# A change to a kernel

A Trainium2 kernel in raw Bass. Each change is traced through the code before it is run; then its result is given, and at the end why.

## The inputs

From the reference program:

~~~python
kernel_name = 'mk_adj_resnorm_d1_adj_256_d23f6e'
_drawn_inputs = setup_inputs
def setup_inputs(seed: int = 0):
    np.random.seed(seed)
    _w = jnp.asarray
    def _rec_inputs():
        import jax
        import jax.numpy as jnp
        _gk = jax.random.key(seed)
        x = -0.0002928 + 1 * jax.random.normal(jax.random.fold_in(_gk, 1), (16, 1024, 256), jnp.float32)
        _a = jax.random.bernoulli(jax.random.fold_in(_gk, 2), 0.03125, (1024, 1024))
        _a = jnp.logical_or(_a, jnp.swapaxes(_a, -1, -2))
        _a = jnp.logical_or(_a, jnp.eye(1024, dtype=bool))
        adj = _a.astype(jnp.int32)
        return x, adj
    x, adj = _rec_inputs()
    def _L0_gnn_setup():
        import jax, jax.numpy as jnp
        import numpy as np
        ALPHA = 0.2
        NEG_INF = -9000000000000000.0
        def _gat(inp, adj_mask, W, a):
            h = jnp.matmul(inp, W)
            F_ = h.shape[-1]
            f1 = jnp.matmul(h, a[:F_, 0])
            f2 = jnp.matmul(h, a[F_:, 0])
            e = jax.nn.leaky_relu(f1[:, :, None] + f2[:, None, :], ALPHA)
            if adj_mask is not None:
                e = jnp.where(adj_mask[None, :, :] > 0, e, NEG_INF)
            att = jax.nn.softmax(e, axis=2)
            h_prime = jnp.einsum('bij,bjf->bif', att, h)
            return jax.nn.elu(h_prime)
        key = jax.random.key(seed)
        ks = jax.random.split(key, 10)
        B, N, Fin, H, O = (16, 1024, 256, 512, 256)
        def xavier(k, shape):
            fan_in, fan_out = (shape[0], shape[-1])
            bound = 1.414 * np.sqrt(6.0 / (fan_in + fan_out))
            return jax.random.uniform(k, shape, jnp.float32, -bound, bound)
        return {'x': jax.random.normal(ks[0], (B, N, Fin), jnp.float32), 'adj': jax.random.randint(ks[1], (N, N), 0, 2, jnp.int32), 'mlp1_w': xavier(ks[2], (Fin, H)), 'mlp1_b': jnp.zeros((H,), jnp.float32), 'mlp2_w': xavier(ks[3], (H, O)), 'mlp2_b': jnp.zeros((O,), jnp.float32), 'W_fc': xavier(ks[4], (H, H)), 'a_fc': xavier(ks[5], (2 * H, 1)), 'W_hand': xavier(ks[6], (O, O)), 'a_hand': xavier(ks[7], (2 * O, 1))}
    _L0_gnn_all = _L0_gnn_setup()
    _L0_gnn_in = {k: v for k, v in _L0_gnn_all.items() if k in ('mlp1_w', 'mlp1_b', 'mlp2_w', 'mlp2_b', 'W_fc', 'a_fc', 'W_hand', 'a_hand', )}
    del _L0_gnn_all
    return {
        "x": x,
        "adj": adj,
        "L0_gnn_mlp1_w": _L0_gnn_in["mlp1_w"],
        "L0_gnn_mlp1_b": _L0_gnn_in["mlp1_b"],
        "L0_gnn_mlp2_w": _L0_gnn_in["mlp2_w"],
        "L0_gnn_mlp2_b": _L0_gnn_in["mlp2_b"],
        "L0_gnn_W_fc": _L0_gnn_in["W_fc"],
        "L0_gnn_a_fc": _L0_gnn_in["a_fc"],
        "L0_gnn_W_hand": _L0_gnn_in["W_hand"],
        "L0_gnn_a_hand": _L0_gnn_in["a_hand"],
    }
def setup_inputs(seed=0):
    import zlib
    import numpy as np
    out = dict(_drawn_inputs(seed))
    spreads = {'L0_gnn_mlp1_b': (0.0, 0.1), 'L0_gnn_mlp2_b': (0.0, 0.1)}
    factors = {}
    for name, (base, spread) in spreads.items():
        noise = np.random.default_rng([zlib.crc32(name.encode()), seed]).standard_normal(out[name].shape)
        drawn = base * np.exp(spread * noise) if base else spread * noise
        out[name] = jnp.asarray(drawn.astype(out[name].dtype))
    for name, factor in factors.items():
        out[name] = (out[name] * factor).astype(out[name].dtype)
    return out
~~~

## The kernel

This version passes the check below. Parts that the changes do not touch are left out, as marked.

~~~python
from contextlib import ExitStack
import concourse.bass as bass
from concourse import mybir
F32 = mybir.dt.float32
F32R = mybir.dt.float32r
BF16 = mybir.dt.bfloat16
I32 = mybir.dt.int32
U8 = mybir.dt.uint8
ALU = mybir.AluOpType
ACT = mybir.ActivationFunctionType
AX = mybir.AxisListType
ALL_MAX = bass.bass_isa.ReduceOp.max
P = 128
BANK = 512
# ... lines 15 to 21 left out
ATT2_BANKS = ((3, 0, 4, 5), (1, 2, 6, 7))
XT_BANKS = ((1, 2), (3, 0))
MLP1_BANKS = ((1, 2, 6, 7), (3, 0, 4, 5))
# ... lines 25 to 69 stand in the diff
    O = w2.shape[1]
    KI, KH, KO, NT = FI // P, H // P, O // P, N // P
    NH = N // BANK
    TH = NT // NH
    ONES = 2
    assert FI == O and NH == 2 and KH == 4 and KO == 2 and KI == 2 and NT == 8 and NB >= 3
    with ExitStack() as ctx:
        def sb(name, shape, dt):
            return ctx.enter_context(nc.sbuf_tensor(name, shape, dt))
        def sem(name):
            return ctx.enter_context(nc.semaphore(name))
        w1_sb = sb("w1_sb", [P, KI, H], F32)
# ... lines 82 to 90 left out
        ident = sb("ident", [P, P], F32)
# ... lines 92 to 99 left out
        act2_t = sb("act2_t", [P, KO, N], F32)
        act2 = sb("act2", [P, NT, O], F32)
        h2_hi = sb("h2_hi", [P, NT, O + ONES], F32R)
        h2_lo = sb("h2_lo", [P, NT, O], F32R)
        y = sb("y", [P, NH, TH, O], F32)
# ... lines 105 to 108 left out
        rsum1 = sb("rsum1", [P, BANK], F32)
        ratio = sb("ratio", [P, N], F32)
        alpha = sb("alpha", [P, N], F32)
# ... lines 112 to 118 stand in the diff
        keys2 = sb("keys2", [P, NT, 2], F32)
        top1 = sb("top1", [P, 1], F32)
        top1_all = sb("top1_all", [P, 1], F32)
# ... lines 122 to 130 left out
        lone = sb("lone", [P, NT], F32)
        best = sb("best", [P, NT], F32)
        top2 = sb("top2", [P, NT], F32)
# ... lines 134 to 144 stand in the diff
        x_loaded = [sem("x_loaded0"), sem("x_loaded1")]
        y_loaded = [sem("y_loaded0"), sem("y_loaded1")]
        y_stored = [sem("y_stored0"), sem("y_stored1")]
        zeroed, consts, ident_set = sem("zeroed"), sem("consts"), sem("ident_set")
        a_used, keys_set, ones_set = sem("a_used"), sem("keys_set"), sem("ones_set")
        adj_seen, adj_turned, adj_used = sem("adj_seen"), sem("adj_turned"), sem("adj_used")
        xt_done, mlp1_done, keys1_done, h_done = sem("xt_done"), sem("mlp1_done"), sem("keys1_done"), sem("h_done")
        sum1_done, mlp2_done = sem("sum1_done"), sem("mlp2_done")
        res_done, h2_done, keys2_done = sem("res_done"), sem("h2_done"), sem("keys2_done")
        gap_spread, row_done = sem("gap_spread"), sem("row_done")
        p1_used, p2_used = sem("p1_used"), sem("p2_used")
        xt_ready, act1_ready = sem("xt_ready"), sem("act1_ready")
        h_hi_ready, h_ready = sem("h_hi_ready"), sem("h_ready")
        keys1_read, top1_ready, top1_shared = sem("keys1_read"), sem("top1_ready"), sem("top1_shared")
        gap_ready, exp_ready, ratio_ready = sem("gap_ready"), sem("exp_ready"), sem("ratio_ready")
# ... lines 160 to 167 stand in the diff
            sem("keys2_read"), sem("low2_ready"), sem("low2_shared"), sem("pos_ready"))
# ... lines 169 to 176 stand in the diff
            def __init__(self, eng, b):
                self.eng, self.b, self.times = eng, b, {}
            def __call__(self, per, n, ahead=0):
                if isinstance(self.b, int):
                    return (self.b + ahead) * per + n
# ... lines 182 to 221 stand in the diff
            return slice(n * P, (n + 1) * P)
        x_v = x.rearrange("b (h t p) f -> b h p t f", p=P, t=TH)
        out_v = out.rearrange("b (h t p) f -> b h p t f", p=P, t=TH)
# ... lines 225 to 227 left out
        a2_rows = u1[:, 0:1, :]
        a_junk = e1[:, 0, :]
        block = ctx.enter_context(nc.Block())
        @block.sync
        def _(sp):
# ... lines 233 to 241 left out
            sp.dma_start(a2_rows[:, 0, :], a2_row[0:1, :].to_broadcast([P, 2 * O])).then_inc(a_loaded, 16)
# ... lines 243 to 246 left out
            def load_x(T, b, ahead):
                for h in range(NH):
# ... lines 249 to 251 left out
                    sp.dma_start(x_in[:], x_v[b + ahead, h]).then_inc(x_loaded[h], 16)
# ... lines 253 to 257 left out
            def store_y(T, b, h):
                sp.wait_ge(y_ready, T(2, h + 1, -1))
# ... lines 260 to 278 left out
            for h in range(NH):
                sp.wait_ge(y_stored[h], 16 * NB)
        @block.gpsimd
        def _(pool):
            pool.memset(ident[:], 0.0).then_inc(zeroed, 1)
# ... lines 284 to 288 left out
            def top(T, ahead):
                pool.wait_ge(top1_ready, T(1, 1, ahead))
# ... lines 291 to 296 left out
            def deviation(T, h):
                pool.wait_ge(var_ready, T(2, h + 1, -1))
                pool.tensor_tensor(rstd[:], var_eps[:], neg_half[:], ALU.pow).then_inc(rstd_ready, 1)
# ... lines 300 to 316 left out
        def _(pe):
            def turn_x(T, ahead, h):
                pe.wait_ge(x_loaded[h], T(16, 16, ahead))
                for k in range(KI):
                    for t in range(TH):
                        last = pe.transpose(ps[:, XT_BANKS[h][k], block_of(t)], x_in[:, t, block_of(k)], ident[:])
                    last.then_inc(xt_done, 1)
            def mlp1(T, ahead, h):
                pe.wait_ge(xt_ready, T(4, 2 * h + 2, ahead))
                for f in range(KH):
                    for k in range(KI):
                        last = pe.matmul(ps[:, MLP1_BANKS[h][f], :], w1_sb[:, k, block_of(f)], x_t[:, k, nodes(h)],
                                         start=(k == 0), stop=(k == KI - 1))
                    last.then_inc(mlp1_done, 1)
            def keys(src, v, n, bank, done):
                for t in range(NT):
                    for k in range(n):
                        last = pe.matmul(ps[:, bank, 2 * t:2 * t + 2], src[:, k, block_of(t)], v[:, k, :],
                                         start=(k == 0), stop=(k == n - 1))
                last.then_inc(done, 1)
            def spread(col, bank, done):
                for t in range(NT):
                    last = pe.matmul(ps[:, bank + t // TH, block_of(t % TH)], col[:, t:t + 1].to_broadcast([P, P]),
                                     ident[:], start=True, stop=True)
                last.then_inc(done, 1)
            def h_tile(T, ahead, t):
                if t >= len(ROLL_BANKS):
                    pe.wait_ge(h_ready, T(8, t - 3, ahead))
                for k in range(KH):
                    last = pe.matmul(ps[:, ROLL_BANKS[t % 4], :], act1[:, k, block_of(t)], wf_sb[:, k, :],
                                     start=(k == 0), stop=(k == KH - 1))
                last.then_inc(h_done, 1)
            def attend1(T, h):
                for j in range(NT):
                    if j == 2 + 3 * h:
                        pe.wait_ge(p1_summed, T(16, 8 * h + 8))
                        if h == 1:
                            pe.wait_ge(normed, T(8, 1))
                        pe.matmul(ps[:, SUM_BANK[h], :], ones[:], p_sum[:], start=True, stop=True).then_inc(sum1_done, 1)
# ... lines 356 to 358 left out
                    for f in range(KH):
# ... lines 360 to 362 left out
                        last = pe.matmul(acc, h_lo[:, j, block_of(f)], p_hi[:, j, :], start=False, stop=(j == NT - 1))
                    last.then_inc(p1_used, 1)
            def attend2(T, h):
                for j in range(NT):
                    pe.wait_ge(p2_ready, T(16, 8 * h + j + 1, -1))
                    for q in range(TH):
# ... lines 369 to 371 left out
                        last = pe.matmul(ps[:, ATT2_BANKS[h][q], 0:O], p_hi[:, j, block_of(q)], h2_lo[:, j, :],
                                         start=False, stop=(j == NT - 1))
                    last.then_inc(p2_used, 1)
            def mlp2(T, h):
                pe.wait_ge(post_done, T(8, 4 * h + 4))
                for o in range(KO):
                    for k in range(KH):
                        last = pe.matmul(ps[:, MLP2_BANKS[h][o], :], w2_sb[:, k, block_of(o)], act1[:, k, nodes(h)],
                                         start=(k == 0), stop=(k == KH - 1))
                    last.then_inc(mlp2_done, 1)
            def iteration(b, second=True, nxt=True):
# ... lines 383 to 390 left out
                if second:
                    pe.wait_ge(h2_ready, T(4, 4, -1))
                    pe.wait_ge(rsum_ready, T(2, 2))
                    pe.wait_ge(normed, T(8, 6))
# ... lines 395 to 399 left out
                if nxt:
                    if second:
                        pe.wait_ge(att2_read, T(8, 2, -1))
# ... lines 403 to 406 left out
                if nxt:
                    mlp1(T, 1, 0)
                    if second:
                        pe.wait_ge(att2_read, T(8, 4, -1))
                    mlp1(T, 1, 1)
                if second:
                    if nxt:
                        pe.wait_ge(act1_ready, T(8, 4, 1))
                    attend2(T, 1)
                if nxt:
                    pe.wait_ge(act1_ready, T(8, 8, 1))
                elif second:
                    pe.wait_ge(att2_read, T(8, 4, -1))
                for n in range(4):
                    for t in (2 * n, 2 * n + 1):
                        for o in range(KO):
                            at = (t % 2) * O + o * P
                            last = pe.transpose(ps[:, ROLL_BANKS[n], at:at + P], act2_t[:, o, block_of(t)], ident[:])
                    last.then_inc(res_done, 1)
                for n in range(4):
                    pe.wait_ge(res_ready, T(4, n + 1))
                    for t in (2 * n, 2 * n + 1):
                        for k in range(KO):
                            last = pe.matmul(ps[:, ROLL_BANKS[n], (t % 2) * O:(t % 2 + 1) * O],
                                             act2_t[:, k, block_of(t)], wh_sb[:, k, :],
                                             start=(k == 0), stop=(k == KO - 1))
                    last.then_inc(h2_done, 1)
                if second:
                    pe.wait_ge(att2_read, T(8, 6, -1))
                keys(act2_t, v2_sb, KO, KEY2_BANK, keys2_done)
                if nxt:
                    keys(act1, v1_sb, KH, KEY1_BANK, keys1_done)
                    for t in range(2):
                        pe.wait_ge(h2_ready, T(4, t + 1))
                        h_tile(T, 1, t)
                    pe.wait_ge(gap_ready, T(1, 1, 1))
                    pe.wait_ge(keys2_read, T(1, 1))
                    spread(gap, ROW_A, gap_spread)
                if second:
                    pe.wait_ge(att2_read, T(8, 8, -1))
                pe.wait_ge(pos_ready, T(1, 1))
                spread(key_pos, ROW_B, row_done)
                if nxt:
                    for t in range(2, NT):
                        if t < 4:
                            pe.wait_ge(h2_ready, T(4, t + 1))
                        h_tile(T, 1, t)
                    pe.wait_ge(ratio_ready, T(2, 2, 1))
                pe.wait_ge(cols_ready, T(1, 1))
                spread(alpha_col, ROW_A, row_done)
                spread(beta_col, ROW_B, row_done)
            pe.wait_ge(ident_set, 1)
            pe.wait_ge(consts, 4)
            for t in range(NT):
                pe.wait_ge(adj_seen, 2 * (t + 1))
                for h in range(NH):
                    if t >= 2:
                        pe.wait_ge(adj_used, 2 * (t - 1) + h - 1)
                    for j in range(TH):
                        last = pe.transpose(ps[:, 4 * (t % 2) + h, block_of(j)],
                                            stage_f[:, t % 2, block_of(h * TH + j)], ident[:])
                    last.then_inc(adj_turned, 1)
# ... lines 469 to 486 left out
            with pe.Fori(1, NB - 1) as b:
                iteration(b)
            iteration(NB - 1, nxt=False)
            T = Turn(pe, NB)
            pe.wait_ge(rows_ready, 4 * NB)
            pe.wait_ge(h2_ready, 4 * NB)
# ... lines 493 to 495 left out
        def _(act):
            act.wait_ge(consts, 4)
            for t in range(NT):
# ... lines 499 to 535 stand in the diff
                        act.activation(act2_t[:, n, nodes(h)], ps[:, MLP2_BANKS[h][n], :], ACT.Relu,
                                       bias=b2_sb[:, n:n + 1]).then_inc(act2_ready, 1)
                    elif kind == "residual":
                        act.wait_ge(res_done, T(4, n + 1))
                        if n == 0 and not first_turn:
                            act.wait_ge(moments_ready, T(8, 8, -1))
# ... lines 542 to 548 stand in the diff
                                       ACT.Copy).then_inc(h2_hi_ready, 1)
                    elif kind == "spread2":
                        act.wait_ge(row_done, T(3, 3))
                        for half in range(NH):
                            act.activation(alpha[:, nodes(half)], ps[:, ROW_A + half, :], ACT.Copy)\
# ... lines 554 to 560 stand in the diff
                        elif n == 0:
                            act.wait_ge(p2_ready, T(16, 8, -1))
                        if n >= 3:
# ... lines 564 to 592 stand in the diff
        def _(dve):
            dve.memset(ones[:], 1.0).then_inc(consts, 1)
            dve.memset(neg_one[:], -1.0).then_inc(consts, 1)
            dve.memset(p_sum[:], 0.0).then_inc(consts, 1)
            dve.memset(rsum2[:], 0.0).then_inc(consts, 1)
            dve.wait_ge(a_loaded, 48)
            dve.wait_ge(w_loaded, 96)
            for k in range(KH):
                for s in range(2):
                    if k + s:
                        dve.wait_ge(keys_set, 2 * k + s)
                    dve.tensor_tensor_reduce(out=a_junk, in0=wf_sb[:, k, :], in1=a_rows[:, s, :], scale=1.0,
                                             scalar=0.0, op0=ALU.mult, op1=ALU.add,
                                             accum_out=v1_sb[:, k, s:s + 1]).then_inc(keys_set, 1)
            for k in range(KO):
                for s in range(2):
                    dve.wait_ge(keys_set, 2 * KH + 2 * k + s)
# ... lines 610 to 626 left out
            for h in range(NH):
                dve.wait_ge(adj_turned, 2 * (NT - 1) + h + 1)
                dve.tensor_scalar(hidden[:, h * TH:(h + 1) * TH, block_of(NT - 1)],
                                  ps[:, 4 * ((NT - 1) % 2) + h, :].rearrange("p (j i) -> p j i", j=TH),
                                  0.5, None, ALU.is_lt).then_inc(adj_used, 1)
            def run(steps, T, link_base):
                links = 0
                def link(ins, alone=False):
                    nonlocal links
                    ins.then_inc(dve_link, 1)
                    links += 1
# ... lines 638 to 645 stand in the diff
                    elif kind == "keys1":
                        dve.wait_ge(keys1_done, T(1, 1, 1))
                        link(dve.tensor_copy(keys1[:].rearrange("p t s -> p (t s)"), ps[:, KEY1_BANK, 0:2 * NT]))
                        dve.tensor_reduce(top1[:], keys1[:, :, 1], AX.X, ALU.max).then_inc(top1_ready, 1)
                    elif kind == "gap1":
                        dve.wait_ge(top1_shared, T(1, 1, 1))
                        dve.tensor_scalar(neg_top[:, 0:1], top1_all[:], -1.0, None, ALU.mult)
# ... lines 653 to 659 stand in the diff
                            dve.wait_ge(ratio_ready, T(2, 2, 1))
                        if n >= 3:
                            dve.wait_ge(p1_summed, T(16, 8 * h + n - 2, ahead))
                        elif h == 1:
# ... lines 664 to 670 stand in the diff
                                          ALU.subtract).then_inc(p1_ready, 1)
                        if n == 0:
                            before = T(2, h, ahead)
                            if not isinstance(before, int) or before > 0:
                                dve.wait_ge(sum1_done, before)
                            ins = dve.tensor_copy(p_sum[:], p_full[:, n % 3, :])
                        else:
# ... lines 678 to 703 stand in the diff
                                          h2_hi[:, 2 * n:2 * n + 2, 0:O].bitcast(F32),
                                          ALU.subtract).then_inc(h2_ready, 1)
                    elif kind == "keys2":
                        dve.wait_ge(keys2_done, T(1, 1))
                        dve.tensor_copy(keys2[:].rearrange("p t s -> p (t s)"), ps[:, KEY2_BANK, 0:2 * NT])\
                           .then_inc(keys2_read, 1)
                        dve.wait_ge(keys2_read, T(1, 1))
                        link(dve.tensor_scalar(neg_key[:], keys2[:, :, 1], -1.0, None, ALU.mult))
                        link(dve.tensor_scalar(slope_key[:], keys2[:, :, 1], SLOPE, None, ALU.mult))
                        dve.tensor_reduce(low2[:], neg_key[:], AX.X, ALU.max).then_inc(low2_ready, 1)
                        link(dve.tensor_scalar(best[:], keys2[:, :, 0], SLOPE, None, ALU.mult))
                    elif kind == "lift2":
# ... lines 716 to 719 left out
                    elif kind == "seen2":
# ... lines 721 to 725 left out
                        dve.tensor_tensor_reduce(out=junk[:], in0=adj_sb[:, n, :],
                                                 in1=ps[:, ROW_B:ROW_B + 2, :].rearrange("p a b -> p (a b)"),
                                                 scale=1.0, scalar=0.0, op0=ALU.mult, op1=ALU.max,
                                                 accum_out=seen[:, n:n + 1]).then_inc(seen_set, 1)
                    elif kind == "rows2":
                        dve.wait_ge(seen_set, T(8, 8))
                        dve.tensor_scalar(lone[:], seen[:], 0.5, NEG_INF, ALU.is_lt, ALU.mult)
                        link(dve.tensor_scalar(best[:], seen[:], lift[:], None, ALU.subtract))
                        link(dve.tensor_tensor(best[:], best[:], keys2[:, :, 0], ALU.add))
                        link(dve.scalar_tensor_tensor(top2[:], best[:], SLOPE, best[:], ALU.mult, ALU.max))
                        link(dve.tensor_tensor(top2[:], top2[:], lone[:], ALU.add))
# ... lines 737 to 743 stand in the diff
                        link(dve.scalar_tensor_tensor(p_full[:, n % 3, :], alpha[:, nodes(h)], keys2[:, n, 1:2],
# ... lines 745 to 791 stand in the diff
    import numpy as np
    import concourse.bacc as bacc
# ... lines 794 to 796 left out
    for name in NAMES:
        a = np.ascontiguousarray(inputs[name])
        arrays[name + "_dram"] = a
        args.append(nc.dram_tensor(name + "_dram", a.shape, mybir.dt.from_np(a.dtype), kind="ExternalInput").ap())
# ... lines 801 to 804 left out
~~~

## The check

Each version is built for the chip and then run in the instruction-level simulator with its race detector on. The run must end, and the outputs must be finite and agree with the reference within bounds. A version can fail by a data race, a semaphore race, a deadlock, NaN or inf, wrong values, a read of memory that it has not written, or a refusal by the build. The simulator fills memory that was never written with NaN and refuses most reads of bytes that still belong to an earlier tile.

## Change 1, to the kernel above

~~~diff
--- before.py
+++ after.py
@@ -25,45 +25,64 @@
 ROLL_BANKS = (3, 0, 4, 5)
 KEY2_BANK, KEY1_BANK = 1, 2
 ROW_A, ROW_B = 1, 6
-def pipelined(first, second, half, n):
-    steps = [(first, half, 0)]
-    for j in range(n):
-        if j + 1 < n:
-            steps.append((first, half, j + 1))
-        steps.append((second, half, j))
+ITEMS = 4
+TILES = 8
+def unit1(h, n, t):
+    return [(t, "full1", h, n), (t + 0.8, "hi1", h, n), (t + 1.7, "lo1", h, n)]
+def unit2(h, n, t):
+    return [(t, "slope2", h, n), (t + 1.0, "top2", h, n), (t + 2.5, "exp2", h, n), (t + 3.3, "hi2", h, n),
+            (t + 4.2, "lo2", h, n)]
+def after1(h, n, t):
+    return [(t, "norm1", h, n), (t + 0.8, "low1", h, n), (t + 1.6, "elu1", h, n), (t + 2.4, "elu_elu1", h, n),
+            (t + 3.2, "add1", h, n)]
+def after2(h, n, t):
+    return [(t, "rsum2", h, n), (t + 0.4, "part2", h, n), (t + 1.5, "elu2", h, n), (t + 2.2, "elu_elu2", h, n),
+            (t + 3.0, "add2", h, n)]
+def layer_norm(h, t):
+    return [(t, "var2", h, 0), (t + 2.0, "shift2", h, 0), (t + 2.5, "scale2", h, 0)]
+def next_graph(t_xt, t_relu, t_keys, t_h):
+    steps = [(t_xt[h] + 0.6 * k, "xt", h, k) for h in range(2) for k in range(2)]
+    steps += [(t_relu + 1.8 * (ITEMS * h + f), "relu1", h, f) for h in range(2) for f in range(ITEMS)]
+    steps += [(t_keys, "keys1", 0, 0), (t_keys + 2, "gap1", 0, 0), (t_keys + 2.5, "exp1", 0, 0),
+              (t_h + 9.5, "ratio1", 0, 0)]
+    steps += [(t_h + 3.5 * (n + 1) + (3.5 if n > 1 else 0), "hi_h", 0, n) for n in range(TILES)]
+    steps += [(t_h + 3.5 * (n + 1) + (3.5 if n > 1 else 0) + 0.7, "lo_h", 0, n) for n in range(TILES)]
+    for n in range(TILES):
+        steps += unit1(0, n, t_h + 10.5 + 2.4 * n)
     return steps
-def merged(main, other):
-    out, k = [], 0
-    for n, step in enumerate(main):
-        out.append(step)
-        while k < len(other) and (k + 1) * len(main) <= (n + 1) * len(other):
-            out.append(other[k])
-            k += 1
-    return out + other[k:]
-def staged(kinds, half, n):
-    out = []
-    for turn in range(n + len(kinds) - 1):
-        for s, kind in reversed(list(enumerate(kinds))):
-            if 0 <= turn - s < n:
-                out.append((kind, half, turn - s))
-    return out
-POST = ("normalise1", "clamp1", "residual1")
-FINAL = ("normalise2", "clamp2", "residual2")
-def plan_attention(nj, second):
-    steps = [("sum1", 0, 0)] + pipelined("weigh1", "split1", 1, nj)
+def timetable(second, nxt):
+    steps = [(6.5, "rsum1", 0, 0), (34.0, "rsum1", 1, 0)]
+    for n in range(TILES):
+        steps += unit1(1, n, 2.6 * n + 1.8)
+    for n in range(ITEMS):
+        steps += after1(0, n, 22.5 + 4.0 * n) + after1(1, n, 43.5 + 2.2 * n)
+    steps += [(50.5 + 0.6 * n, "relu2", 0, n) for n in range(2)] + [(68.3 + 0.6 * n, "relu2", 1, n) for n in range(2)]
+    steps += [(94.5 + 0.6 * n, "residual", 0, n) for n in range(ITEMS)]
+    steps += [(97.0 + 1.8 * n, "hi_h2", 0, n) for n in range(ITEMS)]
+    steps += [(97.7 + 1.8 * n, "lo_h2", 0, n) for n in range(ITEMS)]
+    steps += [(105.8, "keys2", 0, 0), (108.5, "lift2", 0, 0), (141.0, "rows2", 0, 0), (153.0, "spread2", 0, 0)]
+    steps += [(128.5 + 1.5 * n, "seen2", 0, n) for n in range(TILES)]
     if second:
-        steps += merged(pipelined("weigh2", "split2", 0, nj), staged(POST, 0, 4) + [("sum1", 1, 0)])
-        steps += staged(POST, 1, 4)[:6] + [("relu2", 0, 0), ("relu2", 0, 1)] + staged(POST, 1, 4)[6:]
-        steps += merged(pipelined("weigh2", "split2", 1, nj), staged(FINAL, 0, 4))
-        steps += [("scale2", 0, 0)]
-    else:
-        steps += staged(POST, 0, 4) + [("sum1", 1, 0)] + staged(POST, 1, 4)
-        steps += [("relu2", 0, 0), ("relu2", 0, 1)]
-    return steps
+        for n in range(TILES):
+            steps += unit2(0, n, 20.8 + 2.6 * n) + unit2(1, n, 52.5 + 3.2 * n)
+        for n in range(ITEMS):
+            steps += after2(0, n, 60.6 + 4.5 * n) + after2(1, n, 93.3 + 2.4 * n)
+        steps += layer_norm(0, 78.5) + layer_norm(1, 104.5)
+    if nxt:
+        steps += next_graph((61.0, 69.2), 70.5, 116.8, 117.0)
+    return sorted(steps)
+def front_table():
+    return sorted(next_graph((0.0, 2.0), 4.0, 19.0, 20.0))
+def last_table():
+    steps = []
+    for n in range(TILES):
+        steps += unit2(0, n, 2.6 * n) + unit2(1, n, 26.0 + 2.6 * n)
+    for n in range(ITEMS):
+        steps += after2(0, n, 26.2 + 4.0 * n) + after2(1, n, 60.0 + 3.0 * n)
+    return sorted(steps + layer_norm(0, 46.0) + layer_norm(1, 80.0))
+LINKS = {"top2": 1, "add1": 1, "rsum2": 1, "add2": 4, "keys1": 1, "keys2": 3, "rows2": 5}
 def links_of(steps):
-    each = {"weigh2": 1, "residual1": 1, "normalise2": 1, "residual2": 4, "keys1": 1, "keys2": 3,
-            "rows2": 5}
-    return sum(each.get(kind, 0) for kind, _, _ in steps)
+    return sum(LINKS.get(kind, 0) for _, kind, _, _ in steps)
 def build(nc, x, adj, w1, b1, w2, b2, wf, af, wh, ah, out):
     NB, N, FI = x.shape
     H = w1.shape[1]
@@ -112,7 +131,7 @@
         beta = sb("beta", [P, N], F32)
         u1 = sb("u1", [P, 2, BANK], F32)
         e1 = sb("e1", [P, 2, BANK], F32)
-        u2 = sb("u2", [P, 3, O], F32)
+        u2 = sb("u2", [P, 2, O], F32)
         e2 = sb("e2", [P, 2, O], F32)
         junk = sb("junk", [P, N], U8)
         keys1 = sb("keys1", [P, NT, 2], F32)
@@ -134,11 +153,12 @@
         alpha_col = sb("alpha_col", [P, NT], F32)
         beta_col = sb("beta_col", [P, NT], F32)
         slope_key = sb("slope_key", [P, NT], F32)
-        rsum2 = sb("rsum2", [P, 2], F32)
+        rsum2 = sb("rsum2", [P, 2, 2], F32)
         stats = sb("stats", [P, 2, 6], F32)
         moments = sb("moments", [P, TH, 2], F32)
         var_eps = sb("var_eps", [P, TH], F32)
         rstd = sb("rstd", [P, TH], F32)
+        shift = sb("shift", [P, TH], F32)
         ps = ctx.enter_context(nc.psum_tensor("ps", [P, 8, BANK], F32))
         w_loaded, a_loaded = sem("w_loaded"), sem("a_loaded")
         adj_loaded = [sem("adj_loaded0"), sem("adj_loaded1")]
@@ -160,8 +180,8 @@
         p1_full, p1_hi, p1_ready = sem("p1_full"), sem("p1_hi"), sem("p1_ready")
         waited_pool, waited_dve = sem("waited_pool"), sem("waited_dve")
         rsum_ready, p1_summed, seen_set = sem("rsum_ready"), sem("p1_summed"), sem("seen_set")
-        normed, e1_ready, clamped1, e1_done, post_done = (
-            sem("normed"), sem("e1_ready"), sem("clamped1"), sem("e1_done"), sem("post_done"))
+        normed, e1_low, e1_exp, e1_done, post_done = (
+            sem("normed"), sem("e1_low"), sem("e1_exp"), sem("e1_done"), sem("post_done"))
         act2_ready, res_ready, h2_hi_ready, h2_ready = (
             sem("act2_ready"), sem("res_ready"), sem("h2_hi_ready"), sem("h2_ready"))
         keys2_read, low2_ready, low2_shared, pos_ready = (
@@ -169,8 +189,9 @@
         cols_ready, rows_ready = sem("cols_ready"), sem("rows_ready")
         p2_slope, p2_masked, p2_full, p2_hi, p2_ready = (
             sem("p2_slope"), sem("p2_masked"), sem("p2_full"), sem("p2_hi"), sem("p2_ready"))
-        part2_ready, e2_ready, att2_read, e2_done, moments_ready = (
-            sem("part2_ready"), sem("e2_ready"), sem("att2_read"), sem("e2_done"), sem("moments_ready"))
+        rsum2_ready, e2_low, e2_exp, att2_read, e2_done, moments_ready, shift_ready = (
+            sem("rsum2_ready"), sem("e2_low"), sem("e2_exp"), sem("att2_read"), sem("e2_done"),
+            sem("moments_ready"), sem("shift_ready"))
         var_ready, rstd_ready, y_ready, dve_link = (
             sem("var_ready"), sem("rstd_ready"), sem("y_ready"), sem("dve_link"))
         class Turn:
@@ -182,40 +203,8 @@
                 if per not in self.times:
                     self.times[per] = self.eng.snap(self.b * per)
                 return self.times[per] + (ahead * per + n)
-        STEADY = plan_attention(NT, True)
-        NEXT_A = [("split_xt", 0, 0), ("split_xt", 0, 1), ("relu2", 1, 0), ("relu2", 1, 1),
-                  ("split_xt", 1, 0), ("split_xt", 1, 1)]
-        NEXT_A += [("relu1", h, f) for h in range(NH) for f in range(KH)]
-        def tail_plan(second, nxt):
-            steps = (NEXT_A if nxt else [("relu2", 1, 0), ("relu2", 1, 1)])
-            steps = steps + (staged(FINAL, 1, 4) + [("scale2", 1, 0)] if second else [])
-            steps += [("residual", 0, n) for n in range(4)] + [("store_h2", 0, n) for n in range(4)]
-            steps += [("keys2", 0, 0)]
-            if nxt:
-                steps += [("keys1", 0, 0), ("store_h", 0, 0), ("store_h", 0, 1), ("gap1", 0, 0)]
-                steps += [("lift2", 0, 0), ("store_h", 0, 2), ("store_h", 0, 3)]
-                seen_steps = [("seen2", 0, t) for t in range(NT)]
-                more = [("store_h", 0, t) for t in range(4, NT)]
-                steps += merged(seen_steps, more) + [("rows2", 0, 0)]
-                steps += pipelined("weigh1", "split1", 0, NT)[:8]
-                steps += [("spread2", 0, 0)]
-                steps += pipelined("weigh1", "split1", 0, NT)[8:]
-            else:
-                steps += [("lift2", 0, 0)] + [("seen2", 0, t) for t in range(NT)]
-                steps += [("rows2", 0, 0), ("spread2", 0, 0)]
-            return steps
-        FRONT = [("split_xt", h, k) for h in range(NH) for k in range(KI)]
-        FRONT += [("relu1", h, f) for h in range(NH) for f in range(KH)]
-        FRONT += [("keys1", 0, 0)] + [("store_h", 0, t) for t in range(2)] + [("gap1", 0, 0)]
-        FRONT += [("store_h", 0, t) for t in range(2, NT)] + pipelined("weigh1", "split1", 0, NT)
-        LAST = pipelined("weigh2", "split2", 0, NT)
-        LAST += merged(pipelined("weigh2", "split2", 1, NT), staged(FINAL, 0, 4))
-        LAST += [("scale2", 0, 0)] + staged(FINAL, 1, 4) + [("scale2", 1, 0)]
-        def whole(second, nxt):
-            return plan_attention(NT, second) + tail_plan(second, nxt)
-        LINKS_FRONT = links_of(FRONT)
-        LINKS_FIRST = links_of(whole(False, True))
-        LINKS = links_of(whole(True, True))
+        FRONT, FIRST, STEADY = front_table(), timetable(False, True), timetable(True, True)
+        FINISH, LAST = timetable(True, False), last_table()
         def nodes(h):
             return slice(h * BANK, (h + 1) * BANK)
         def block_of(n):
@@ -499,37 +488,40 @@
                 act.activation(h2_hi[:, t, O:O + ONES], ones[:, 0:ONES], ACT.Copy).then_inc(ones_set, 1)
             act.wait_ge(w_loaded, 96)
             def run(steps, T):
-                for kind, h, n in steps:
-                    if kind == "split_xt":
+                for _, kind, h, n in steps:
+                    if kind == "xt":
                         act.wait_ge(xt_done, T(4, 2 * h + n + 1, 1))
                         act.activation(x_t[:, n, nodes(h)], ps[:, XT_BANKS[h][n], :], ACT.Copy).then_inc(xt_ready, 1)
                     elif kind == "relu1":
                         act.wait_ge(mlp1_done, T(8, 4 * h + n + 1, 1))
                         act.activation(act1[:, n, nodes(h)], ps[:, MLP1_BANKS[h][n], :], ACT.Relu,
                                        bias=b1_sb[:, n:n + 1]).then_inc(act1_ready, 1)
-                    elif kind == "store_h":
+                    elif kind == "hi_h":
                         act.wait_ge(h_done, T(8, n + 1, 1))
                         act.activation(h_hi[:, n, :], ps[:, ROLL_BANKS[n % 4], :], ACT.Copy).then_inc(h_hi_ready, 1)
-                    elif kind == "gap1":
+                    elif kind == "exp1":
                         act.wait_ge(gap_ready, T(1, 1, 1))
                         act.activation(key_exp[:, 0, :], keys1[:, :, 1], ACT.Exp, bias=neg_top[:, 0:1])
                         act.activation(key_exp[:, 1, :], keys1[:, :, 1], ACT.Exp, bias=neg_top[:, 1:2],
                                        scale=SLOPE).then_inc(exp_ready, 1)
+                    elif kind == "ratio1":
                         act.wait_ge(gap_spread, T(1, 1, 1))
                         for half in range(NH):
                             act.activation(ratio[:, nodes(half)], ps[:, ROW_A + half, :], ACT.Exp,
                                            scale=1.0 - SLOPE).then_inc(ratio_ready, 1)
-                    elif kind == "weigh1":
-                        ahead = 1 - h
-                        act.wait_ge(p1_full, T(16, 8 * h + n + 1, ahead))
+                    elif kind == "hi1":
+                        act.wait_ge(p1_full, T(16, 8 * h + n + 1, 1 - h))
                         if h == 1:
                             act.wait_ge(p1_used, T(16, n + 1))
                         act.activation(p_hi[:, n, :], p_full[:, n % 3, :], ACT.Copy).then_inc(p1_hi, 1)
-                    elif kind == "normalise1":
+                    elif kind == "low1":
                         act.wait_ge(normed, T(8, 4 * h + n + 1))
-                        act.activation(e1[:, n % 2, :], u1[:, n % 2, :], ACT.Exp).then_inc(e1_ready, 1)
-                    elif kind == "clamp1":
-                        act.wait_ge(clamped1, T(8, 4 * h + n + 1))
+                        act.activation(e1[:, n % 2, :], u1[:, n % 2, :], ACT.Relu, scale=-1.0).then_inc(e1_low, 1)
+                    elif kind == "elu1":
+                        act.wait_ge(e1_low, T(8, 4 * h + n + 1))
+                        act.activation(e1[:, n % 2, :], e1[:, n % 2, :], ACT.Exp, scale=-1.0).then_inc(e1_exp, 1)
+                    elif kind == "elu_elu1":
+                        act.wait_ge(e1_exp, T(8, 4 * h + n + 1))
                         act.activation(e1[:, n % 2, :], e1[:, n % 2, :], ACT.Exp, bias=neg_one[:]).then_inc(e1_done, 1)
                     elif kind == "relu2":
                         act.wait_ge(mlp2_done, T(4, 2 * h + n + 1))
@@ -542,7 +534,7 @@
                         act.activation(act2[:, 2 * n:2 * n + 2, :],
                                        ps[:, ROLL_BANKS[n], :].rearrange("p (t o) -> p t o", t=2),
                                        ACT.Identity, bias=neg_one[:]).then_inc(res_ready, 1)
-                    elif kind == "store_h2":
+                    elif kind == "hi_h2":
                         act.wait_ge(h2_done, T(4, n + 1))
                         act.activation(h2_hi[:, 2 * n:2 * n + 2, 0:O],
                                        ps[:, ROLL_BANKS[n], :].rearrange("p (t o) -> p t o", t=2),
@@ -554,7 +546,7 @@
                                .then_inc(rows_ready, 1)
                             act.activation(beta[:, nodes(half)], ps[:, ROW_B + half, :], ACT.Copy)\
                                .then_inc(rows_ready, 1)
-                    elif kind == "weigh2":
+                    elif kind == "slope2":
                         if n == 0 and h == 0:
                             act.wait_ge(rows_ready, T(4, 0))
                             act.wait_ge(p1_summed, T(16, 16 * (0 if last_turn else 1)))
@@ -564,29 +556,41 @@
                             act.wait_ge(p2_ready, T(16, 8 * h + n - 2, -1))
                         act.activation(p_full[:, n % 3, :], beta[:, nodes(h)], ACT.Identity,
                                        bias=slope_key[:, n:n + 1]).then_inc(p2_slope, 1)
-                    elif kind == "split2":
+                    elif kind == "exp2":
                         act.wait_ge(p2_masked, T(16, 8 * h + n + 1, -1))
                         act.activation(p_full[:, n % 3, :], p_full[:, n % 3, :], ACT.Exp).then_inc(p2_full, 1)
+                    elif kind == "hi2":
                         act.wait_ge(p2_full, T(16, 8 * h + n + 1, -1))
                         if h == 1:
                             act.wait_ge(p2_used, T(16, n + 1, -1))
                         else:
                             act.wait_ge(p1_used, T(16, 0 if last_turn else 8 + n + 1))
                         act.activation(p_hi[:, n, :], p_full[:, n % 3, :], ACT.Copy).then_inc(p2_hi, 1)
-                    elif kind == "normalise2":
-                        act.wait_ge(part2_ready, T(8, 4 * h + n + 1, -1))
-                        act.activation(e2[:, n % 2, :], ps[:, ATT2_BANKS[h][n], 0:O], ACT.Exp,
-                                       scale=rsum2[:, n % 2:n % 2 + 1]).then_inc(e2_ready, 1)
-                    elif kind == "clamp2":
-                        act.wait_ge(att2_read, T(8, 4 * h + n + 1, -1))
+                    elif kind == "part2":
+                        act.wait_ge(rsum2_ready, T(8, 4 * h + n + 1, -1))
+                        act.activation(e2[:, n % 2, :], ps[:, ATT2_BANKS[h][n], 0:O], ACT.Relu,
+                                       scale=rsum2[:, n % 2, 1:2]).then_inc(e2_low, 1)
+                        act.activation(u2[:, n % 2, :], ps[:, ATT2_BANKS[h][n], 0:O], ACT.Relu,
+                                       scale=rsum2[:, n % 2, 0:1]).then_inc(att2_read, 1)
+                    elif kind == "elu2":
+                        act.wait_ge(e2_low, T(8, 4 * h + n + 1, -1))
+                        act.activation(e2[:, n % 2, :], e2[:, n % 2, :], ACT.Exp, scale=-1.0).then_inc(e2_exp, 1)
+                    elif kind == "elu_elu2":
+                        act.wait_ge(e2_exp, T(8, 4 * h + n + 1, -1))
                         act.activation(e2[:, n % 2, :], e2[:, n % 2, :], ACT.Exp, bias=neg_one[:]).then_inc(e2_done, 1)
+                    elif kind == "scale2":
+                        act.wait_ge(shift_ready, T(2, h + 1, -1))
+                        for t in range(TH):
+                            ins = act.activation(y[:, h, t, :], y[:, h, t, :], ACT.Identity,
+                                                 bias=shift[:, t:t + 1], scale=rstd[:, t:t + 1])
+                        ins.then_inc(y_ready, 1)
             last_turn, first_turn = False, True
             run(FRONT, Turn(act, -1))
-            run(whole(False, True), Turn(act, 0))
+            run(FIRST, Turn(act, 0))
             first_turn = False
             with act.Fori(1, NB - 1) as b:
-                run(whole(True, True), Turn(act, b))
-            run(whole(True, False), Turn(act, NB - 1))
+                run(STEADY, Turn(act, b))
+            run(FINISH, Turn(act, NB - 1))
             last_turn = True
             run(LAST, Turn(act, NB))
         @block.vector
@@ -638,8 +642,8 @@
                     dve.wait_ge(dve_link, link_base + links)
                     if alone:
                         dve.sem_inc(waited_dve)
-                for kind, h, n in steps:
-                    if kind == "store_h":
+                for _, kind, h, n in steps:
+                    if kind == "lo_h":
                         dve.wait_ge(h_hi_ready, T(8, n + 1, 1))
                         dve.tensor_tensor(h_lo[:, n, :], ps[:, ROLL_BANKS[n % 4], :], h_hi[:, n, :].bitcast(F32),
                                           ALU.subtract).then_inc(h_ready, 1)
@@ -653,7 +657,7 @@
                         dve.tensor_scalar(neg_top[:, 1:2], top1_all[:], -SLOPE, None, ALU.mult)
                         dve.tensor_scalar(gap[:], keys1[:, :, 0], top1_all[:], RATIO_CAP, ALU.add, ALU.min)\
                            .then_inc(gap_ready, 1)
-                    elif kind == "weigh1":
+                    elif kind == "full1":
                         ahead = 1 - h
                         if h == 0 and n == 0:
                             dve.wait_ge(exp_ready, T(1, 1, 1))
@@ -664,7 +668,7 @@
                             dve.wait_ge(p1_summed, T(16, 8))
                         dve.tensor_scalar(p_full[:, n % 3, :], ratio[:, nodes(h)], key_exp[:, 0, n:n + 1],
                                           key_exp[:, 1, n:n + 1], ALU.mult, ALU.max).then_inc(p1_full, 1)
-                    elif kind == "split1":
+                    elif kind == "lo1":
                         ahead = 1 - h
                         dve.wait_ge(p1_hi, T(16, 8 * h + n + 1, ahead))
                         dve.tensor_tensor(p_lo[:, n, :], p_full[:, n % 3, :], p_hi[:, n, :].bitcast(F32),
@@ -678,26 +682,23 @@
                             dve.wait_ge(p1_summed, T(16, 8 * h + n, ahead))
                             ins = dve.tensor_tensor(p_sum[:], p_sum[:], p_full[:, n % 3, :], ALU.add)
                         ins.then_inc(p1_summed, 1)
-                    elif kind == "sum1":
+                    elif kind == "rsum1":
                         dve.wait_ge(sum1_done, T(2, h + 1))
                         dve.reciprocal(rsum1[:], ps[:, SUM_BANK[h], :]).then_inc(rsum_ready, 1)
-                    elif kind == "normalise1":
+                    elif kind == "norm1":
                         if n >= 2 or h == 1:
                             dve.wait_ge(post_done, T(8, 4 * h + n - 1))
                         dve.wait_ge(rsum_ready, T(2, h + 1))
                         dve.wait_ge(p1_used, T(16, 8 * h + 8))
                         dve.tensor_tensor(u1[:, n % 2, :], ps[:, ATT1_BANKS[h][n], :], rsum1[:], ALU.mult)\
                            .then_inc(normed, 1)
-                    elif kind == "clamp1":
-                        dve.wait_ge(e1_ready, T(8, 4 * h + n + 1))
-                        dve.tensor_scalar(e1[:, n % 2, :], e1[:, n % 2, :], 1.0, None, ALU.min).then_inc(clamped1, 1)
-                    elif kind == "residual1":
+                    elif kind == "add1":
                         dve.wait_ge(e1_done, T(8, 4 * h + n + 1))
                         link(dve.scalar_tensor_tensor(u1[:, n % 2, :], u1[:, n % 2, :], 0.0, e1[:, n % 2, :],
                                                       ALU.max, ALU.add))
                         dve.scalar_tensor_tensor(act1[:, n, nodes(h)], u1[:, n % 2, :], -1.0, act1[:, n, nodes(h)],
                                                  ALU.add, ALU.add).then_inc(post_done, 1)
-                    elif kind == "store_h2":
+                    elif kind == "lo_h2":
                         dve.wait_ge(h2_hi_ready, T(4, n + 1))
                         dve.tensor_tensor(h2_lo[:, 2 * n:2 * n + 2, :],
                                           ps[:, ROLL_BANKS[n], :].rearrange("p (t o) -> p t o", t=2),
@@ -737,7 +738,7 @@
                         link(dve.tensor_tensor(alpha_col[:], keys2[:, :, 0], top2[:], ALU.subtract))
                         dve.scalar_tensor_tensor(beta_col[:], keys2[:, :, 0], SLOPE, top2[:], ALU.mult, ALU.subtract)\
                            .then_inc(cols_ready, 1)
-                    elif kind == "weigh2":
+                    elif kind == "top2":
                         if n == 0 and h == 0:
                             dve.wait_ge(rows_ready, T(4, 0))
                         dve.wait_ge(p2_slope, T(16, 8 * h + n + 1, -1))
@@ -745,47 +746,45 @@
                                                       p_full[:, n % 3, :], ALU.add, ALU.max))
                         dve.scalar_tensor_tensor(p_full[:, n % 3, :], hidden[:, n, nodes(h)], NEG_INF,
                                                  p_full[:, n % 3, :], ALU.mult, ALU.add).then_inc(p2_masked, 1)
-                    elif kind == "split2":
+                    elif kind == "lo2":
                         dve.wait_ge(p2_hi, T(16, 8 * h + n + 1, -1))
                         dve.tensor_tensor(p_lo[:, n, :], p_full[:, n % 3, :], p_hi[:, n, :].bitcast(F32),
                                           ALU.subtract).then_inc(p2_ready, 1)
-                    elif kind == "normalise2":
-                        bank = ps[:, ATT2_BANKS[h][n], :]
+                    elif kind == "rsum2":
                         dve.wait_ge(p2_used, T(16, 8 * h + 8, -1))
-                        link(dve.reciprocal(rsum2[:, n % 2:n % 2 + 1], bank[:, O:O + 1]))
-                        dve.tensor_scalar(u2[:, n % 3, :], bank[:, 0:O], rsum2[:, n % 2:n % 2 + 1], 0.0,
-                                          ALU.mult, ALU.max).then_inc(part2_ready, 1)
-                    elif kind == "clamp2":
-                        dve.wait_ge(e2_ready, T(8, 4 * h + n + 1, -1))
-                        dve.tensor_scalar(e2[:, n % 2, :], e2[:, n % 2, :], 1.0, None, ALU.min).then_inc(att2_read, 1)
-                    elif kind == "residual2":
-                        u = u2[:, n % 3, :]
-                        tile = h * TH + n
+                        if n >= 2 or h == 1:
+                            dve.wait_ge(att2_read, T(8, 4 * h + n - 1, -1))
+                        link(dve.reciprocal(rsum2[:, n % 2, 0:1], ps[:, ATT2_BANKS[h][n], O:O + 1]))
+                        dve.tensor_scalar(rsum2[:, n % 2, 1:2], rsum2[:, n % 2, 0:1], -1.0, None, ALU.mult)\
+                           .then_inc(rsum2_ready, 1)
+                    elif kind == "add2":
+                        u = u2[:, n % 2, :]
                         dve.wait_ge(e2_done, T(8, 4 * h + n + 1, -1))
                         link(dve.tensor_tensor(u, u, e2[:, n % 2, :], ALU.add))
-                        link(dve.tensor_tensor(u, u, act2[:, tile, :], ALU.add))
+                        link(dve.tensor_tensor(u, u, act2[:, h * TH + n, :], ALU.add))
                         dve.wait_ge(y_loaded[h], T(16, 0))
                         link(dve.scalar_tensor_tensor(y[:, h, n, :], u, 0.0, y[:, h, n, :], ALU.max, ALU.add))
                         link(dve.bn_stats(stats[:, n % 2, :], y[:, h, n, :]), alone=True)
                         dve.bn_aggr(moments[:, n, :], stats[:, n % 2, :]).then_inc(moments_ready, 1)
-                    elif kind == "scale2":
+                    elif kind == "var2":
                         dve.wait_ge(moments_ready, T(8, 4 * h + 4, -1))
                         dve.tensor_scalar(var_eps[:], moments[:, :, 1], LN_EPS, None, ALU.add).then_inc(var_ready, 1)
+                    elif kind == "shift2":
                         dve.wait_ge(rstd_ready, T(2, h + 1, -1))
-                        for t in range(TH):
-                            ins = dve.tensor_scalar(y[:, h, t, :], y[:, h, t, :], moments[:, t, 0:1],
-                                                    rstd[:, t:t + 1], ALU.subtract, ALU.mult)
-                        ins.then_inc(y_ready, 1)
+                        dve.scalar_tensor_tensor(shift[:], moments[:, :, 0], -1.0, rstd[:], ALU.mult, ALU.mult)\
+                           .then_inc(shift_ready, 1)
                 assert links == links_of(steps), (links, links_of(steps))
             dve.wait_ge(keys_set, 12)
             run(FRONT, Turn(dve, -1), 0)
-            run(whole(False, True), Turn(dve, 0), LINKS_FRONT)
-            base = LINKS_FRONT + LINKS_FIRST
+            base = links_of(FRONT)
+            run(FIRST, Turn(dve, 0), base)
+            base += links_of(FIRST)
             with dve.Fori(1, NB - 1) as b:
                 T = Turn(dve, b)
-                run(whole(True, True), T, T(LINKS, base, -1))
-            run(whole(True, False), Turn(dve, NB - 1), base + (NB - 2) * LINKS)
-            run(LAST, Turn(dve, NB), base + (NB - 2) * LINKS + links_of(whole(True, False)))
+                run(STEADY, T, T(links_of(STEADY), base, -1))
+            base += (NB - 2) * links_of(STEADY)
+            run(FINISH, Turn(dve, NB - 1), base)
+            run(LAST, Turn(dve, NB), base + links_of(FINISH))
 NAMES = ["x", "adj", "L0_gnn_mlp1_w", "L0_gnn_mlp1_b", "L0_gnn_mlp2_w", "L0_gnn_mlp2_b", "L0_gnn_W_fc",
          "L0_gnn_a_fc", "L0_gnn_W_hand", "L0_gnn_a_hand"]
 def kernel(**inputs):
~~~

### Trace

1. Hunks in diff order.
- Plan: `pipelined`, `merged`, `staged` and `plan_attention` give way to timed tuples sorted by `timetable`, `front_table` and `last_table`; `LINKS` counts `dve_link`.
- Buffers: `u2` goes from 3 slots to 2, `rsum2` becomes [P, 2, 2], `shift` [P, TH] is new.
- Semaphores: `e1_low`, `e1_exp`, `rsum2_ready`, `e2_low`, `e2_exp` and `shift_ready` replace `e1_ready`, `clamped1`, `part2_ready` and `e2_ready`.
- `tail_plan` and `whole` go; FRONT, STEADY and LAST are now built from the tables, and FIRST and FINISH come.
- ACT: steps are renamed, `gap1` splits into `exp1` and `ratio1`, ELU becomes Relu/Exp/Exp, and `part2` and `scale2` move to ACT.
- DVE: the clamps go, `rsum2` makes both signs, `shift2` replaces the per-tile scaling.
- The `base` bookkeeping is rewritten.

2. Space. `u2` loses 256 × 4 = 1024 bytes per partition; `rsum2` gains 8 and `shift` 16. The total falls.

3. Arithmetic of the new ELU. `low1` gives e = relu(-u), `elu1` gives exp(-e) = exp(min(u, 0)), and `elu_elu1` gives exp(that - 1), the elu of an elu on the negative side plus 1. `add1` adds max(u, 0) and then -1. For u < 0, elu(elu(u)) = exp(exp(u) - 1) - 1, which agrees. In `part2` the scale `rsum2[:, n % 2, 1:2]` holds -1/sum, so Relu gives relu(-u), and column 0 gives relu(u). The values hold.

4. Are `e1` and `e2` reused safely? `low1` follows `normed`, whose producer `norm1` waits `post_done` at `4 * h + n - 1`, so item n-2 has finished with that slot of `e1`. For `e2`, `rsum2` waits only for `att2_read` of item n-2, not for `add2` of n-2. In STEADY h=0, n=2 has `rsum2` at 69.6 on DVE, and `add2` n=0 sits at 63.6 earlier in that same DVE stream, so `rsum2_ready` for n=2 follows `add2` n=0. For h=1, `rsum2` n=2 is at 98.1 and `add2` n=0 at 96.3: also earlier. In LAST h=1, 66.0 against 63.0. Closed by DVE order plus `rsum2_ready`.

5. Do `shift` and `rstd` survive until ACT reads them? `scale2` waits `shift_ready`, produced after DVE waited `rstd_ready`. The next overwrite of both follows `var2` h=1 (STEADY 104.5), which waits `moments_ready`, fed by `add2` after `e2_done` from ACT's `elu_elu2` h=1 at 95.5 and later. ACT's `scale2` h=0 stands at 81.0 in the same queue, and the Trainium skill calls that queue strict FIFO. Ordered.

6. Does the ring of `p_full` change hands without a cycle? In a turn, `full1(1,7)` is at 20.0, `hi1(1,7)` at 20.8, `lo1(1,7)` at 21.7. `slope2(0,0)` is at 20.8 and waits `p1_summed` for 16 × (b + 1), which needs `lo1(1,7)`, which needs `hi1(1,7)`. On ACT these two tie on time: 2.6 × 7 rounds to 18.2 and the sum to 20.0, so the next key "hi1" < "slope2" places `hi1` first. The tie resolves the safe way.

7. FRONT on ACT: `relu1` runs to 16.6, DVE `keys1` is at 19.0 and `gap1` at 21.0, ACT `exp1` at 21.5, `hi_h` 0 and 1 at 23.5 and 27.0, `ratio1` at 29.5, `hi_h` 2 at 34.0. PE issues `spread(gap, ROW_A, gap_spread)` after tiles 0 and 1 in the printed iteration, before tile 2. These agree; the prologue's own PE lines are left out.

8. Now the waits that no hunk alters but whose surroundings move. In ACT's `run`, the residual branch keeps `act.wait_ge(res_done, T(4, n + 1))` and `if n == 0 and not first_turn:` with `act.wait_ge(moments_ready, T(8, 8, -1))`. In turn b that is 8(b - 1) + 8 = 8b. The old `tail_plan` placed all of `staged(FINAL, 1, 4)` before `("residual", 0, n)`. Does the new table?

9. `moments_ready` rises by one per `add2`, on `bn_aggr`; that is the printed producer, eight per graph. Turn b handles graph b - 1, so 8b is reached only when all four `add2` items of h=1 in this same turn are done. Each waits `e2_done` at T(8, 4h + n + 1, -1); for h=1, n=3 that is again 8b, incremented by ACT's `elu_elu2`.

10. STEADY order on ACT near 94: `steps += [(94.5 + 0.6 * n, "residual", 0, n) ...]` and `after2(1, n, 93.3 + 2.4 * n)`.
- n=0: `part2` 93.7, `elu2` 94.8, `elu_elu2` 95.5.
- n=1: `part2` 96.1, `elu_elu2` 97.9.
- n=3: `part2` 100.9, `elu_elu2` 102.7.
- `residual` n=0: 94.5.

The sorted ACT stream therefore reads `part2(1,0)`, `residual(0,0)`, `elu2(1,0)`, and so on. `sorted` compares times first, and there is no tie here.

11. First loop trip, b = 1. FIRST ran with `first_turn = True`, so it skipped the wait, and with `second` False it produced no moments. In the trip, the four h=0 `add2` items (times 63.6, 68.1, 72.6, 77.1) bring `moments_ready` to 4. ACT reaches `residual(0,0)` and waits for 8. DVE reaches `add2(1,0)` at 96.3 and waits `e2_done` ≥ 5, while `e2_done` stands at 4, because `elu_elu2(1,0)` lies behind the blocked wait in ACT's own stream. Can another engine raise either count? No printed line increments `e2_done` outside ACT or `moments_ready` outside `add2`. ACT waits on DVE, and DVE waits on ACT.

12. A middle trip b = 8 would need 64 with 60 available, and FINISH 8(NB - 1) with four missing; the same cycle recurs. LAST has no residual step and is free of it. Other engines only pile up behind: PE waits `res_ready`, then the rest stops.

13. Link counts: `add2` makes four links (two adds, the `y` combination, `bn_stats`), `rsum2` one, `add1` one, `top2` one; these match `LINKS`, so the printed assertion holds.

14. Weighing: the buffers and values traced hold, and the cycle at `residual(0,0)` in turn 1 is certain on every schedule, since both streams are fixed in program order. No earlier fault was found in FRONT or FIRST. The forecast is a hang in the first trip of the loop.

Verdict before the run: it deadlocks (chance of passing: 4 in 100).

### Result

The version failed with a data race.

~~~text
RaceCondition: Single-core race (core 0)
READ(rsum1) without proper synchronization with prior op WRITE(rsum1) which is DVE instruction #132, but this READ is only synchronized with DVE instructions through #130.
Prior Instruction I-3800 : DVE Reciprocal wait:S[sum1_done]>=2 out=[dt.float32@rsum1_set:[[512, 128], [1, 512]]] in=[dt.float32@ps_set:[[4096, 128], [1, 512]]]  update:S[rsum_ready]++1
Current Instruction I-3804 : DVE TensorTensor wait:S[p1_used]>=8 out=[dt.float32@u1_set+512:[[1024, 128], [1, 512]]] in=[dt.float32@ps_set+1536:[[4096, 128], [1, 512]], dt.float32@rsum1_set:[[512, 128], [1, 512]]] op=AluOpType.mult  update:S[normed]++1
~~~

## Trying a fix

The message names one DVE buffer: WRITE(rsum1), instruction I-3800, waits `sum1_done` >= 2, so it is `rsum1` of h=1 in turn 0. I-3804 waits `p1_used` >= 8 and writes slot 1 of `u1`: a `norm1` of h=0, n=3 by the times. The table puts `(34.0, "rsum1", 1, 0)` before `norm1(0,3)` at 22.5 + 12 = 34.5. That item waits only `rsum_ready` >= 1 and would divide by the other half's sum, so a stronger wait would not help. The write has to follow `add1(0,3)` at 37.7, whose `e1_done` wait covers the last h=0 read, and precede `norm1(1,0)` at 43.5. The same slip, a time contradicting a dependency, stands in steps 8 to 11: `residual(0,0)` needs `add2(1,3)` at 103.5. The residual, `hi_h2` and `lo_h2` steps must all follow it.

~~~diff
--- before.py
+++ after.py
@@ -52,5 +52,5 @@
     return steps
 def timetable(second, nxt):
-    steps = [(6.5, "rsum1", 0, 0), (34.0, "rsum1", 1, 0)]
+    steps = [(6.5, "rsum1", 0, 0), (38.0, "rsum1", 1, 0)]
     for n in range(TILES):
         steps += unit1(1, n, 2.6 * n + 1.8)
@@ -58,7 +58,7 @@
         steps += after1(0, n, 22.5 + 4.0 * n) + after1(1, n, 43.5 + 2.2 * n)
     steps += [(50.5 + 0.6 * n, "relu2", 0, n) for n in range(2)] + [(68.3 + 0.6 * n, "relu2", 1, n) for n in range(2)]
-    steps += [(94.5 + 0.6 * n, "residual", 0, n) for n in range(ITEMS)]
-    steps += [(97.0 + 1.8 * n, "hi_h2", 0, n) for n in range(ITEMS)]
-    steps += [(97.7 + 1.8 * n, "lo_h2", 0, n) for n in range(ITEMS)]
+    steps += [(103.6 + 0.6 * n, "residual", 0, n) for n in range(ITEMS)]
+    steps += [(106.1 + 1.8 * n, "hi_h2", 0, n) for n in range(ITEMS)]
+    steps += [(106.8 + 1.8 * n, "lo_h2", 0, n) for n in range(ITEMS)]
     steps += [(105.8, "keys2", 0, 0), (108.5, "lift2", 0, 0), (141.0, "rows2", 0, 0), (153.0, "spread2", 0, 0)]
     steps += [(128.5 + 1.5 * n, "seen2", 0, n) for n in range(TILES)]
~~~

At 38.0 all h=0 reads of `rsum1` are finished and the h=1 reads follow. Residuals at 103.6 to 105.4 follow `elu_elu2(1,3)` and `add2(1,3)`, and `keys2` at 105.8 still follows the last residual that PE needs. The last `lo_h2` at 112.2 precedes `hi_h(0)` at 120.5. Space and link counts stay. The risk is the left-out order of the Pool and SP streams and of PE's bank waits, against which `lift2` and `xt` have moved. Chance of passing: 66 in 100.

The patched version passed the check.

The run confirms that the new order of `rsum1` and of the `residual`, `hi_h2` and `lo_h2` steps passes the check together; the patched version was not run on a chip, and no run tested either move alone. The patch cures the fault and keeps the table. It gives up the planned overlap of residuals with `after2(1, n)`. Making the `n == 0` wait for all eight moments per item would not alone mend the second fault. `residual(0,2)` at 95.7 writes tiles 4 and 5 of `act2`, so it would still have to wait for `add2(1,1)`, whose `elu_elu2(1,1)` stands later in ACT's stream, at 97.9.

## Why change 1 failed

The deciding rule comes from the message: a read must be synchronized with the write before it, even on one engine. Before the change, `staged(POST, 0, 4) + [("sum1", 1, 0)]` kept the reciprocal after all four items of half 0. A chip would be harmed: VectorE's queue is strict FIFO, so the multiply follows the overwrite and takes half 1's sums. The Trainium skill's VectorE page adds that an unwaited same-engine read may see a stale tail.

The trace in hindsight. No step visited `rsum1`. Step 1 folded the new table into one line, and step 14 declared "No earlier fault was found in FRONT or FIRST", though FIRST's DVE stream had not been checked for this single buffer. Setting `(34.0, "rsum1", 1, 0)` beside `after1(0, n, 22.5 + 4.0 * n)` was enough to show it.

The cycle of steps 8 to 12 follows from the printed code. It starts in turn 1, after the reported race in turn 0, so no run reached it. The patched version lacks it, since its residuals come after the last `add2`. Step 14 ranked it first wrongly.

To carry over. When fixed step lists become a timed, sorted table, compare, for each buffer or slot that is reused, the place of the next write with that of the last read of the old contents, and check that the reader's wait count names the right write. Times fix only the order in which one engine issues its steps; a read there must still be synchronized with the write before it, and between engines a semaphore must order the steps. Check also that no wait needs a step that stands behind it, directly or through another engine's stream.
